# Ordering of the PSUM readers and the kept-tile stores in the layer 2 graph convolution

A Trainium2 kernel in raw Bass, reviewed for correctness before it was run.

## The reference

~~~python
import numpy as np
import jax
import jax.numpy as jnp
def _softmax(x, axis=-1):
    return jax.nn.softmax(x, axis=axis)
def _gelu(x):
    return jax.nn.gelu(x, approximate=True)
def _silu(x):
    return jax.nn.silu(x)
def _sigmoid(x):
    return jax.nn.sigmoid(x)
def _layernorm(x, axis=-1, eps=1e-5):
    m = jnp.mean(x, axis=axis, keepdims=True)
    v = jnp.var(x, axis=axis, keepdims=True)
    return (x - m) / jnp.sqrt(v + eps)
def _scatter_add(tgt, idx, src, axis=0):
    return tgt.at[idx].add(src)
def _segment_sum(src, seg, n):
    return jax.ops.segment_sum(src, seg, n)
kernel_name = 'mk_adj_resnorm_d4_adj_256_d4dc5c'
def setup_inputs(seed: int = 0):
    np.random.seed(seed)
    _w = jnp.asarray
    def _rec_inputs():
        import jax
        import jax.numpy as jnp
        _gk = jax.random.key(seed)
        x = -0.0005207 + 1.001 * jax.random.normal(jax.random.fold_in(_gk, 1), (4096, 256), jnp.float32)
        _a = jax.random.bernoulli(jax.random.fold_in(_gk, 2), 0.00390625, (4096, 4096))
        _a = jnp.logical_or(_a, jnp.swapaxes(_a, -1, -2))
        _a = jnp.logical_or(_a, jnp.eye(4096, dtype=bool))
        _af = _a.astype(jnp.float32)
        _af = _af * jax.random.uniform(jax.random.fold_in(_gk, 3), (4096, 4096), jnp.float32, 0.05, 1)
        adj = _af
        return x, adj
    x, adj = _rec_inputs()
    def _L0_gnn_setup():
        import jax, jax.numpy as jnp
        import numpy as np
        N = 8192
        DIM = 256
        HEADS = 4
        HD = DIM // HEADS
        SCALE = HD ** (-0.5)
        key = jax.random.key(seed)
        ks = jax.random.split(key, 8)
        x = jax.random.normal(ks[0], (N, DIM), dtype=jnp.float32)
        adj_matrix = jax.random.uniform(ks[1], (N, N), dtype=jnp.float32)
        attn_mask = jax.random.randint(ks[2], (N, N), 0, 2, dtype=jnp.int32)
        Wqkv = jax.random.normal(ks[3], (DIM, 3 * DIM), dtype=jnp.float32) * DIM ** (-0.5)
        bqkv = jnp.zeros((3 * DIM,), dtype=jnp.float32)
        Wout = jax.random.normal(ks[4], (DIM, DIM), dtype=jnp.float32) * DIM ** (-0.5)
        bout = jnp.zeros((DIM,), dtype=jnp.float32)
        graph_bias = jax.random.normal(ks[5], (1, 1, 1), dtype=jnp.float32) * 0.1
        return {'x': x, 'adj_matrix': adj_matrix, 'attn_mask': attn_mask, 'Wqkv': Wqkv, 'bqkv': bqkv, 'Wout': Wout, 'bout': bout, 'graph_bias': graph_bias}
    _L0_gnn_all = _L0_gnn_setup()
    _L0_gnn_in = {k: v for k, v in _L0_gnn_all.items() if k in ('Wqkv', 'bqkv', 'Wout', 'bout', 'graph_bias', )}
    del _L0_gnn_all
    def _L1_gnn_setup():
        import jax, jax.numpy as jnp
        import numpy as np
        NEG_INF = -9000000000000000.0
        NEG_SLOPE = 0.2
        key = jax.random.key(seed)
        k1, k2, k3, k4 = jax.random.split(key, 4)
        N, d_in, d_out = (8192, 256, 256)
        x = jax.random.normal(k1, (N, d_in), dtype=jnp.float32)
        adj = jax.random.randint(k2, (N, N), 0, 2).astype(jnp.float32)
        W = jax.random.normal(k3, (d_in, d_out), dtype=jnp.float32) * (1.0 / np.sqrt(d_in))
        a = jax.random.normal(k4, (2 * d_out,), dtype=jnp.float32) * (1.0 / np.sqrt(2 * d_out))
        return {'x': x, 'adj': adj, 'W': W, 'a': a}
    _L1_gnn_all = _L1_gnn_setup()
    _L1_gnn_in = {k: v for k, v in _L1_gnn_all.items() if k in ('W', 'a', )}
    del _L1_gnn_all
    def _L2_gnn_setup():
        import jax, jax.numpy as jnp
        import numpy as np
        N = 8192
        F_IN = 256
        F_OUT = 256
        key = jax.random.key(seed)
        k1, k2, k3, k4 = jax.random.split(key, 4)
        x = jax.random.normal(k1, (N, F_IN), dtype=jnp.float32)
        adj = jax.random.uniform(k2, (N, N), dtype=jnp.float32)
        bound = 1.0 / np.sqrt(F_IN)
        W = jax.random.uniform(k3, (F_OUT, F_IN), minval=-bound, maxval=bound, dtype=jnp.float32)
        b = jax.random.uniform(k4, (F_OUT,), minval=-bound, maxval=bound, dtype=jnp.float32)
        return {'x': x, 'adj': adj, 'W': W, 'b': b}
    _L2_gnn_all = _L2_gnn_setup()
    _L2_gnn_in = {k: v for k, v in _L2_gnn_all.items() if k in ('W', 'b', )}
    del _L2_gnn_all
    def _L3_gnn_setup():
        import jax, jax.numpy as jnp
        import numpy as np
        N = 8192
        F_IN = 256
        F_OUT = 256
        key = jax.random.key(seed)
        k1, k2, k3 = jax.random.split(key, 3)
        H = jax.random.normal(k1, (N, F_IN), dtype=jnp.float32)
        A_tilde = jax.random.uniform(k2, (N, N), dtype=jnp.float32)
        limit = np.sqrt(6.0 / (F_IN + F_OUT)).astype(np.float32)
        W = jax.random.uniform(k3, (F_IN, F_OUT), dtype=jnp.float32, minval=-limit, maxval=limit)
        return {'H': H, 'A_tilde': A_tilde, 'W': W}
    _L3_gnn_all = _L3_gnn_setup()
    _L3_gnn_in = {k: v for k, v in _L3_gnn_all.items() if k in ('W', )}
    del _L3_gnn_all
    return {
        "x": x,
        "adj": adj,
        "L0_gnn_Wqkv": _L0_gnn_in["Wqkv"],
        "L0_gnn_bqkv": _L0_gnn_in["bqkv"],
        "L0_gnn_Wout": _L0_gnn_in["Wout"],
        "L0_gnn_bout": _L0_gnn_in["bout"],
        "L0_gnn_graph_bias": _L0_gnn_in["graph_bias"],
        "L1_gnn_W": _L1_gnn_in["W"],
        "L1_gnn_a": _L1_gnn_in["a"],
        "L2_gnn_W": _L2_gnn_in["W"],
        "L2_gnn_b": _L2_gnn_in["b"],
        "L3_gnn_W": _L3_gnn_in["W"],
    }
def reference(x, adj, L0_gnn_Wqkv, L0_gnn_bqkv, L0_gnn_Wout, L0_gnn_bout, L0_gnn_graph_bias, L1_gnn_W, L1_gnn_a, L2_gnn_W, L2_gnn_b, L3_gnn_W):
    import jax
    import jax.numpy as jnp
    def _L0_gnn_ref(x, adj_matrix, attn_mask, Wqkv, bqkv, Wout, bout, graph_bias):
        import jax, jax.numpy as jnp
        import numpy as np
        N = 8192
        DIM = 256
        HEADS = 4
        HD = DIM // HEADS
        SCALE = HD ** (-0.5)
        n, d = x.shape
        qkv = x @ Wqkv + bqkv
        q, k, v = jnp.split(qkv, 3, axis=-1)
        def split_heads(t):
            return t.reshape(n, HEADS, HD).transpose(1, 0, 2)
        qh, kh, vh = (split_heads(q), split_heads(k), split_heads(v))
        scores = jnp.einsum('hnd,hmd->hnm', qh, kh) * SCALE
        scores = scores + graph_bias * adj_matrix[None, :, :]
        scores = jnp.where(attn_mask[None, :, :] == 0, jnp.float32(-1000000000.0), scores)
        attn = jax.nn.softmax(scores, axis=-1)
        out = jnp.einsum('hnm,hmd->hnd', attn, vh)
        out = out.transpose(1, 0, 2).reshape(n, d)
        return out @ Wout + bout
    def _L1_gnn_ref(x, adj, W, a):
        import jax, jax.numpy as jnp
        import numpy as np
        NEG_INF = -9000000000000000.0
        NEG_SLOPE = 0.2
        d_out = W.shape[1]
        Wh = x @ W
        e_src = Wh @ a[:d_out]
        e_dst = Wh @ a[d_out:]
        e = jax.nn.leaky_relu(e_src[:, None] + e_dst[None, :], NEG_SLOPE)
        N = Wh.shape[0]
        mask = (adj > 0) | jnp.eye(N, dtype=bool)
        e = jnp.where(mask, e, NEG_INF)
        alpha = jax.nn.softmax(e, axis=1)
        h = alpha @ Wh
        return h
    def _L2_gnn_ref(x, adj, W, b):
        import jax, jax.numpy as jnp
        import numpy as np
        N = 8192
        F_IN = 256
        F_OUT = 256
        rowsum = adj.sum(axis=1)
        d_inv_sqrt = jnp.power(rowsum, -0.5)
        d_inv_sqrt = jnp.where(jnp.isinf(d_inv_sqrt), 0.0, d_inv_sqrt)
        adj_norm = d_inv_sqrt[:, None] * adj * d_inv_sqrt[None, :]
        h = adj_norm @ x
        return h @ W.T + b
    def _L3_gnn_ref(H, A_tilde, W):
        import jax, jax.numpy as jnp
        import numpy as np
        N = 8192
        F_IN = 256
        F_OUT = 256
        d_inv_sqrt = jnp.sum(A_tilde, axis=1) ** (-0.5)
        A_norm = d_inv_sqrt[:, None] * A_tilde * d_inv_sqrt[None, :]
        H_next = A_norm @ H @ W
        return jax.nn.relu(H_next)
    x = _layernorm(x + _L0_gnn_ref(x, adj, adj, L0_gnn_Wqkv, L0_gnn_bqkv, L0_gnn_Wout, L0_gnn_bout, L0_gnn_graph_bias), axis=-1)
    x = _layernorm(x + _L1_gnn_ref(x, adj, L1_gnn_W, L1_gnn_a), axis=-1)
    x = _layernorm(x + _L2_gnn_ref(x, adj, L2_gnn_W, L2_gnn_b), axis=-1)
    x = _layernorm(x + _L3_gnn_ref(x, adj, L3_gnn_W), axis=-1)
    return x
_drawn_inputs = setup_inputs
def setup_inputs(seed=0):
    import zlib
    import numpy as np
    out = dict(_drawn_inputs(seed))
    spreads = {'L0_gnn_bqkv': (0.0, 0.1), 'L0_gnn_bout': (0.0, 0.1)}
    factors = {}
    for name, (base, spread) in spreads.items():
        noise = np.random.default_rng([zlib.crc32(name.encode()), seed]).standard_normal(out[name].shape)
        drawn = base * np.exp(spread * noise) if base else spread * noise
        out[name] = jnp.asarray(drawn.astype(out[name].dtype))
    for name, factor in factors.items():
        out[name] = (out[name] * factor).astype(out[name].dtype)
    return out
~~~

## The kernel before

This version failed with a data race:

~~~text
PsumBankConflict: PSUM bank conflict (core 0): DVE READ(g2_turn0) and the earlier Activation READ(g2_turn0) both use PSUM bank 0, partitions 0-31, and nothing orders them: the earlier instruction is Activation instruction #1786 and engine DVE is only synchronized with Activation instructions through #1785. Two engines may not access one 2048-byte PSUM bank within the same 32-partition quadrant at the same time, reads included and whether or not their bytes overlap (here partitions 0-127 on Activation and 0-127 on DVE): the bank is one single-ported RAM per partition and the hardware does not arbitrate. On trn2 the NEFF runs to completion and NRT reports TRAINIUM_NC_ERROR_TYPE_PSUM_COLLISION (NRT_EXEC_COMPLETED_WITH_ERR, code 1004), a colliding read can return corrupted data and a colliding Activation or DVE write is mostly dropped; measured for every pairing of a PE write, an Activation read or write and a DVE read or write in one block, clean across quadrants and across banks. Order the two with a semaphore wait, or put them on different banks. (neuron-cc's scheduler fences such pairs, in a pass concourse does not run; Tile serializes the accesses to each PSUM bank.)
Prior Instruction I-14703 : ACT Activation out=[dt.float32@g2_kept_set:[[6144, 128], [1, 512]]] in=[dt.float32@g2_turn0_set:[[512, 128], [1, 512]], 0, 1, 0] func=ActivationFunctionType.Copy  update:S[g2_tile_kept]++1
[cut]
~~~

Parts that the change does not touch are left out, as marked.

~~~python
from contextlib import ExitStack
import concourse.bass as bass
from concourse import mybir
F32 = mybir.dt.float32
F32R = mybir.dt.float32r
ALU = mybir.AluOpType
ACT = mybir.ActivationFunctionType
AX = mybir.AxisListType
P = 128
N = 4096
D = 256
H = 4
HD = D // H
NT = N // P
DH = D // P
BANK = 512
SCALE = HD ** -0.5
MASKED = -1.0e9
NO_EDGE = -9.0e15
SLOPE = 0.2
EPS = 1e-5
LOWEST = -3.0e38
# ... lines 23 to 34 left out
class Space:
# ... lines 36 to 39 left out
    def sb(self, name, shape, dtype=F32):
        return self.ctx.enter_context(self.nc.sbuf_tensor(f"{self.phase}_{name}", shape, dtype))
    def ps(self, name, shape=(P, BANK)):
        return self.ctx.enter_context(self.nc.psum_tensor(f"{self.phase}_{name}", list(shape), F32))
    def sem(self, name):
        if self.cleared:
            return self.cleared.pop()
        made = self.nc.alloc_semaphore(f"{self.phase}_{name}")
# ... lines 48 to 93 left out
def layer0_keys_values(nc, x, Wqkv, bqkv, kT, v_heads, value_stored):
    CT = 4
    CN = CT * P
    CHUNKS = N // CN
    x_tiles = tiles_of(x)
    w_rows = tiles_of(Wqkv)
    with ExitStack() as ctx:
# ... lines 101 to 123 left out
        WEIGHT_LOADS = 2 * DH + 1 + 2 * H + 1
# ... lines 125 to 226 left out
def layer0_attention(nc, x, adj, Wqkv, bqkv, Wout, bout, graph_bias, kT, v_heads, x1, x1_stored):
    CT = 2
    CN = CT * P
    CHUNKS = N // CN
    PIECE = 1024
    PIECES = N // PIECE
    BEATS = CT * PIECES
    GROUP = NT // BEATS
    CHUNK_BEATS = H * BEATS
    AHEAD = 14
    EXP_AHEAD = 5
    BP = 512
    BIAS_LOAD = 10
    BIAS_BEATS = (12, 14, 15, 17, 18, 20, 21, 23)
    UNITS = H * CHUNKS
    x_tiles, adj_tiles, x1_tiles, w_rows = tiles_of(x), tiles_of(adj), tiles_of(x1), tiles_of(Wqkv)
    with ExitStack() as ctx:
# ... lines 244 to 296 left out
        CONST_LOADS = 2 * DH + 2 + 2 * H + 1 + 1
# ... lines 298 to 513 left out
        def _(dve):
# ... lines 515 to 517 left out
            HALVES = PIECE // BP
# ... lines 519 to 612 left out
def layer1_values(nc, x1, W, a, wh_hi, wh_lo, minus_src, dst_row, cleared):
    CT = 4
    CN = CT * P
    CHUNKS = N // CN
# ... lines 617 to 737 left out
class Aggregator:
    CT = 4
    CN = CT * P
    CHUNKS = N // CN
    STEPS = NT
    RING = 4
    LAG = 3
    def __init__(self, space, values_hi, values_lo, ident):
        self.values_hi, self.values_lo, self.ident = values_hi, values_lo, ident
        self.hi = space.sb("hi", [P, self.RING, self.CN], F32R)
        self.lo = space.sb("lo", [P, self.RING, self.CN], F32R)
        self.outT = space.sb("outT", [P, DH, self.CN])
        self.turn_bank = [space.ps(f"turn{i}") for i in range(self.RING)]
        self.out_bank = [space.ps(f"out{i}") for i in range(DH)]
        self.turned = space.sem("turned")
# ... lines 753 to 756 left out
    def turn(self, pe, c, step, weights):
        g, slot = self.STEPS * c + step, step % self.RING
        wait(pe, self.lo_ready, g - self.RING + 1)
        for t, block in enumerate(weights):
            last = pe.transpose(self.turn_bank[slot][:, t * P:(t + 1) * P], block, self.ident[:])
        last.then_inc(self.turned, 1)
    def multiply(self, pe, c, step, m):
        slot = step % self.RING
        pe.wait_ge(self.lo_ready, self.STEPS * c + step + 1)
        for half in range(DH):
            if step == 0:
                wait(pe, self.outT_ready[half], c)
            at = slice(m * D + half * P, m * D + (half + 1) * P)
            first, final = step == 0, step == self.STEPS - 1
            pe.matmul(self.out_bank[half][:], self.values_hi[:, at], self.hi[:, slot, :], start=first, stop=False)
            pe.matmul(self.out_bank[half][:], self.values_hi[:, at], self.lo[:, slot, :], start=False, stop=False)
# ... lines 773 to 775 left out
    def read_hi(self, act, c, step):
        g, slot = self.STEPS * c + step, step % self.RING
        act.wait_ge(self.turned, g + 1)
        wait(act, self.multiplied, g - self.RING + 1)
        act.activation(self.hi[:, slot, :], self.turn_bank[slot][:], ACT.Copy).then_inc(self.hi_ready, 1)
    def read_lo(self, dve, c, step):
        g, slot = self.STEPS * c + step, step % self.RING
        dve.wait_ge(self.hi_ready, g + 1)
        dve.tensor_tensor(self.lo[:, slot, :], self.turn_bank[slot][:], self.hi[:, slot, :].bitcast(F32),
                          ALU.subtract).then_inc(self.lo_ready, 1)
    def keep_out(self, eng, copy, half, c, out_used):
        eng.wait_ge(self.multiplied, self.STEPS * (c + 1))
        wait(eng, out_used, c)
        copy(self.outT[:, half, :], self.out_bank[half][:]).then_inc(self.outT_ready[half], 1)
# ... lines 790 to 795 left out
def layer1_attention(nc, x1, adj, wh_hi, wh_lo, minus_src, dst_row, inv_deg2, inv_deg3, x2, x2_stored, cleared):
    CT, CN, CHUNKS, STEPS, LAG = Aggregator.CT, Aggregator.CN, Aggregator.CHUNKS, Aggregator.STEPS, Aggregator.LAG
    UNITS = 4
    UC = N // UNITS
    US = UC // P
    ITEMS = UNITS * CT
    SLOTS = 6
    FIRST_SLOT = (0, 2)
    TURN_SLOTS = ((2, 3, 0, 1), (2, 3, 4, 5))
    LOAD_SLOTS = ((0, 1, 2, 3), (4, 5, 2, 3))
    adj_tiles, x1_tiles, x2_tiles = tiles_of(adj), tiles_of(x1), tiles_of(x2)
    with ExitStack() as ctx:
# ... lines 808 to 852 left out
        POOL_ITEMS = [(n, t) for n in range(UNITS - 1) for t in (2, 3)]
        DVE_ITEMS = [(n, t) for n in range(UNITS) for t in range(CT) if (n, t) not in POOL_ITEMS]
# ... lines 855 to 873 left out
        def _(sync):
            def load(i, k, n):
                c = 2 * i + k
                slot = LOAD_SLOTS[k][n]
                if slot in (2, 3):
                    wait_apart(sync, ag.turned, STEPS * (c - 1) + US * (slot - 1), passed_sync)
                else:
                    wait_apart(sync, ag.turned, STEPS * (c - 1), passed_sync)
                q = quarter(k, slot)
                sync.dma_start(unit[:, slot, :, :], adj_tiles[:, bass.ds(c * CT, CT), q * UC:(q + 1) * UC])\
# ... lines 884 to 941 left out
        def _(pe):
# ... lines 943 to 955 left out
            def body(i, last):
                for k in range(2):
                    c = 2 * i + k
                    has_before = not (isinstance(c, int) and c == 0)
                    for step in range(STEPS):
                        n, col = step // US, step % US * P
                        slot = TURN_SLOTS[k][n]
# ... lines 963 to 967 left out
                        elif has_before:
                            ag.multiply(pe, c - 1, STEPS + step - LAG, column_tile(1 - k, STEPS + step - LAG))
                        if step == 6 and has_before:
                            back(c - 1)
            paired_chunks(pe, body)
            for step in range(STEPS - LAG, STEPS):
                ag.multiply(pe, CHUNKS - 1, step, column_tile(1, step))
            back(CHUNKS - 1)
        @block.scalar
        def _(act):
# ... lines 978 to 1002 left out
            def body(i, last):
                for k in range(2):
                    c = 2 * i + k
                    more = not (last and k == 1)
                    has_before = not (isinstance(c, int) and c == 0)
                    for step in range(STEPS):
                        ag.read_hi(act, c, step)
                        if step == 2 and has_before:
# ... lines 1011 to 1015 left out
                        for n, start in enumerate((8, 12, 16, 24)):
                            if more and step in (start, start + 1):
                                for t in range(2):
                                    add_rows(*following(i, k), n, 2 * (step - start) + t)
                        if more and step == STEPS - 1:
                            for t in range(CT):
                                exponentials(*following(i, k), 0, t)
# ... lines 1023 to 1025 left out
        def _(dve):
# ... lines 1027 to 1099 left out
            MASKS = {9: [(0, 0), (0, 1)], 13: [(1, 0), (1, 1)], 18: [(2, 0), (2, 1)],
                     26: [(3, 0), (3, 1)], 27: [(3, 2), (3, 3)]}
            MAXIMA = {10: [(0, 0)], 11: [(0, 1)], 14: [(1, 0)], 15: [(1, 1)], 16: [(0, 2)], 17: [(0, 3)],
                      19: [(2, 0)], 20: [(2, 1)], 22: [(1, 2)], 23: [(1, 3)], 28: [(3, 0), (3, 1)],
                      29: [(3, 2), (3, 3)], 30: [(2, 2), (2, 3)]}
            def body(i, last):
                for k in range(2):
                    c = 2 * i + k
                    more = not (last and k == 1)
                    has_before = not (isinstance(c, int) and c == 0)
                    nxt = following(i, k)
                    for step in range(STEPS):
                        ag.read_lo(dve, c, step)
                        if step == 2 and has_before:
                            ag.keep_out(dve, dve.tensor_copy, 1, c - 1, out_back)
                        if step <= 5:
                            for t in range(2):
                                item = 2 * step + t
                                logits(i, k, 1 + item // CT, item % CT)
                        if step == 7 and has_before:
                            add_out(c - 1)
                        if step == 12:
                            if has_before:
                                ln.normalise(dve, y, c - 1)
                            invert_sums(c)
                        if not more:
                            continue
                        if step == 8:
                            start_rows(c + 1)
                        for n, t in MASKS.get(step, ()):
                            masks(*nxt, n, t)
                        for n, t in MAXIMA.get(step, ()):
                            read_max(*nxt, n, t)
                        if step == 27:
                            add_row_parts(c + 1)
                        if step == 30:
                            make_shift(c + 1)
                        if step == 31:
                            for t in range(CT):
                                logits(*nxt, 0, t)
            paired_chunks(dve, body)
            ag.keep_out(dve, dve.tensor_copy, 1, CHUNKS - 1, out_back)
            add_out(CHUNKS - 1)
            ln.normalise(dve, y, CHUNKS - 1)
def clear(nc, semaphores):
    with nc.Block() as block:
        @block.gpsimd
        def _(pool):
            for semaphore in semaphores:
                pool.sem_clear(semaphore)
def scaled_rows(nc, phase, x, inv_deg, rows_hi, rows_lo, cleared=None):
    CT = 4
    CHUNKS = NT // CT
    x_tiles = tiles_of(x)
    with ExitStack() as ctx:
        sp = Space(nc, ctx, phase, cleared)
        xs = sp.sb("xs", [P, 2, CT, D])
        scaled = sp.sb("scaled", [P, 2, CT * D])
        x_loaded = [sp.sem(f"x_loaded{k}") for k in range(2)]
        row_scaled = [sp.sem(f"row_scaled{k}") for k in range(2)]
        hi_ready = sp.sem("hi_ready")
        lo_ready = [sp.sem(f"lo_ready{k}") for k in range(2)]
        block = ctx.enter_context(nc.Block())
        @block.sync
        def _(sync):
            for u in range(CHUNKS):
                k = u % 2
                wait(sync, row_scaled[k], CT * (u // 2))
                sync.dma_start(xs[:, k, :, :], x_tiles[:, u * CT:(u + 1) * CT, :]).then_inc(x_loaded[k], 16)
        @block.scalar
        def _(act):
            for u in range(CHUNKS):
                k = u % 2
                act.wait_ge(row_scaled[k], CT * (u // 2 + 1))
                act.activation(rows_hi[:, u * CT * D:(u + 1) * CT * D], scaled[:, k, :], ACT.Copy).then_inc(hi_ready, 1)
        @block.vector
        def _(dve):
            def split(u):
                k = u % 2
                at = slice(u * CT * D, (u + 1) * CT * D)
                dve.wait_ge(hi_ready, u + 1)
                dve.tensor_tensor(rows_lo[:, at], scaled[:, k, :], rows_hi[:, at].bitcast(F32), ALU.subtract)\
                   .then_inc(lo_ready[k], 1)
            for u in range(CHUNKS):
                k = u % 2
                dve.wait_ge(x_loaded[k], 16 * (u // 2 + 1))
                wait(dve, lo_ready[k], u // 2)
                for t in range(CT):
                    dve.tensor_scalar(scaled[:, k, t * D:(t + 1) * D], xs[:, k, t, :],
                                      inv_deg[:, u * CT + t:u * CT + t + 1], None, ALU.mult).then_inc(row_scaled[k], 1)
                if u:
                    split(u - 1)
            split(CHUNKS - 1)
def graph_convolution(nc, phase, x, adj, W, b, inv_deg, rows_hi, rows_lo, x_next, next_stored, adjT, adjT_stored):
    CT, CN, CHUNKS, STEPS, LAG = Aggregator.CT, Aggregator.CN, Aggregator.CHUNKS, Aggregator.STEPS, Aggregator.LAG
    UNITS = 4
    UC = N // UNITS
    US = UC // P
    KEPT = 4
    SETS = STEPS // KEPT
    KEEP_SLOTS = 3
    adj_tiles, x_tiles, next_tiles, w_rows = tiles_of(adj), tiles_of(x), tiles_of(x_next), tiles_of(W)
    with ExitStack() as ctx:
        sp = Space(nc, ctx, phase)
        unit = sp.sb("unit", [P, UNITS, CT, UC])
        ident = sp.sb("ident", [P, P])
        kept = sp.sb("kept", [P, KEEP_SLOTS, KEPT * CN])
        w_in = sp.sb("w_in", [P, DH, D])
        w = sp.sb("w", [P, DH, D])
        b_rows = sp.sb("b_rows", [P, D])
        y = sp.sb("y", [P, CT, D])
        relu = sp.sb("relu", [P, CT, D])
        scale = sp.sb("scale", [P, CT])
        ag = Aggregator(sp, rows_hi, rows_lo, ident)
        ln = LayerNorm(sp, CT)
        rows_bank = [sp.ps(f"rows{i}") for i in range(2)]
        ident_made = sp.sem("ident_made")
        const_loaded = sp.sem("const_loaded")
        w_turned = sp.sem("w_turned")
        w_ready = sp.sem("w_ready")
        adj_loaded = [sp.sem(f"adj_loaded{i}") for i in range(UNITS)]
        tile_kept = sp.sem("tile_kept")
        y_loaded = sp.sem("y_loaded")
        projected = sp.sem("projected")
        scale_ready = sp.sem("scale_ready")
        relu_ready = sp.sem("relu_ready")
        bias_added = sp.sem("bias_added")
        y_ready = sp.sem("y_ready")
        block = ctx.enter_context(nc.Block())
        CONST_LOADS = 2
        @block.sync
        def _(sync):
            def load(c, q):
                wait(sync, ag.turned, STEPS * (c - 1) + US * (q + 1))
                sync.dma_start(unit[:, q, :, :], adj_tiles[:, bass.ds(c * CT, CT), q * UC:(q + 1) * UC])\
                    .then_inc(adj_loaded[q], 16)
            def store(c, n, slot):
                g = SETS * c + n
                sync.wait_ge(tile_kept, KEPT * (g + 1))
                sync.dma_start(adjT[:, bass.ds(g * KEPT * CN, KEPT * CN)], kept[:, slot, :]).then_inc(adjT_stored, 16)
            sync.dma_start(w_in[:], w_rows).then_inc(const_loaded, 16)
            sync.dma_start(b_rows[:], b.rearrange("(o d) -> o d", o=1).to_broadcast([P, D])).then_inc(const_loaded, 16)
            for q in range(UNITS):
                load(0, q)
            def body(i, last):
                for k in range(2):
                    c = 2 * i + k
                    wait(sync, next_stored, 16 * c)
                    sync.dma_start(y[:], x_tiles[:, bass.ds(c * CT, CT), :]).then_inc(y_loaded, 16)
                    for n in range(SETS):
                        if not (last and k == 1) and n % 2 == 1:
                            load(c + 1, n // 2)
                        store(c, n, n % KEEP_SLOTS)
            paired_chunks(sync, body)
            sync.wait_ge(next_stored, 16 * CHUNKS)
            sync.wait_ge(adjT_stored, 16 * SETS * CHUNKS)
        @block.gpsimd
        def _(pool):
            make_identity(pool, ident, ident_made)
            ln.constants(pool)
            def finish(c):
                ln.power(pool, c)
                pool.wait_ge(ln.norm_done, CT * (c + 1))
                pool.dma_start(next_tiles[:, bass.ds(c * CT, CT), :], y[:]).then_inc(next_stored, 16)
            finish(0)
            with pool.Fori(1, CHUNKS) as c:
                finish(c)
        @block.tensor
        def _(pe):
            pe.wait_ge(ident_made, 2)
            pe.wait_ge(const_loaded, 16 * CONST_LOADS)
            for half in range(DH):
                for out in range(DH):
                    last = pe.transpose(rows_bank[half][:, out * P:(out + 1) * P],
                                        w_in[:, out, half * P:(half + 1) * P], ident[:])
                last.then_inc(w_turned, 1)
            pe.wait_ge(w_ready, DH)
            def project(c):
                for half in range(DH):
                    pe.wait_ge(ag.outT_ready[half], c + 1)
                wait(pe, y_ready, c)
                for t in range(CT):
                    for half in range(DH):
                        last = pe.matmul(rows_bank[t // 2][:, t % 2 * D:(t % 2 + 1) * D],
                                         ag.outT[:, half, t * P:(t + 1) * P], w[:, half, :],
                                         start=half == 0, stop=half == DH - 1)
                last.then_inc(projected, 1)
            def body(i, last):
                for k in range(2):
                    c = 2 * i + k
                    has_before = not (isinstance(c, int) and c == 0)
                    for step in range(STEPS):
                        q, col = step // US, step % US * P
                        if step % US == 0:
                            pe.wait_ge(adj_loaded[q], 16 * (c + 1))
                        wait(pe, tile_kept, STEPS * c + step - ag.RING + 1)
                        ag.turn(pe, c, step, [unit[:, q, t, col:col + P] for t in range(CT)])
                        if step >= LAG:
                            ag.multiply(pe, c, step - LAG, step - LAG)
                        elif has_before:
                            ag.multiply(pe, c - 1, STEPS + step - LAG, STEPS + step - LAG)
                        if step == 6 and has_before:
                            project(c - 1)
            paired_chunks(pe, body)
            for step in range(STEPS - LAG, STEPS):
                ag.multiply(pe, CHUNKS - 1, step, step)
            project(CHUNKS - 1)
        @block.scalar
        def _(act):
            def copy(out, in_):
                return act.activation(out, in_, ACT.Copy)
            def keep_tile(c, step):
                n, part = step // KEPT, step % KEPT
                if part == 0:
                    wait(act, adjT_stored, 16 * (SETS * c + n - KEEP_SLOTS + 1))
                act.activation(kept[:, n % KEEP_SLOTS, part * CN:(part + 1) * CN], ag.turn_bank[step % ag.RING][:], ACT.Copy)\
                   .then_inc(tile_kept, 1)
            def body(i, last):
                for k in range(2):
                    c = 2 * i + k
                    has_before = not (isinstance(c, int) and c == 0)
                    for step in range(STEPS):
                        ag.read_hi(act, c, step)
                        keep_tile(c, step)
                        if step == 2 and has_before:
                            ag.keep_out(act, copy, 0, c - 1, projected)
            paired_chunks(act, body)
            ag.keep_out(act, copy, 0, CHUNKS - 1, projected)
        @block.vector
        def _(dve):
            dve.wait_ge(const_loaded, 16 * CONST_LOADS)
            for half in range(DH):
                dve.wait_ge(w_turned, half + 1)
                dve.tensor_copy(w[:, half, :], rows_bank[half][:, 0:D]).then_inc(w_ready, 1)
            def add_rows(c):
                dve.wait_ge(projected, c + 1)
                dve.wait_ge(y_loaded, 16 * (c + 1))
                dve.tensor_copy(scale[:], inv_deg[:, bass.ds(c * CT, CT)]).then_inc(scale_ready, 1)
                dve.wait_ge(scale_ready, c + 1)
                for t in range(CT):
                    rows = rows_bank[t // 2][:, t % 2 * D:(t % 2 + 1) * D]
                    dve.scalar_tensor_tensor(out=relu[:, t, :], in0=rows, scalar=scale[:, t:t + 1], in1=b_rows[:],
                                             op0=ALU.mult, op1=ALU.add).then_inc(relu_ready, 1)
                dve.wait_ge(relu_ready, CT * (c + 1))
                dve.tensor_tensor(y[:], y[:], relu[:], ALU.add).then_inc(y_ready, 1)
                dve.wait_ge(y_ready, c + 1)
                ln.statistics(dve, y, c)
            def body(i, last):
                for k in range(2):
                    c = 2 * i + k
                    has_before = not (isinstance(c, int) and c == 0)
                    for step in range(STEPS):
                        ag.read_lo(dve, c, step)
                        if step == 2 and has_before:
                            ag.keep_out(dve, dve.tensor_copy, 1, c - 1, projected)
                        if step == 9 and has_before:
                            add_rows(c - 1)
                        if step == 13 and has_before:
                            ln.normalise(dve, y, c - 1)
            paired_chunks(dve, body)
            ag.keep_out(dve, dve.tensor_copy, 1, CHUNKS - 1, projected)
            add_rows(CHUNKS - 1)
            ln.normalise(dve, y, CHUNKS - 1)
def turned_convolution(nc, phase, x, adjT, W, inv_deg, rows_hi, rows_lo, x_next, next_stored):
    CT, CN, CHUNKS, STEPS = Aggregator.CT, Aggregator.CN, Aggregator.CHUNKS, Aggregator.STEPS
    KEPT = 4
    SETS = STEPS // KEPT
    PAIR = 2
    PAIRS = STEPS // PAIR
    RING = 4
    x_tiles, next_tiles, w_rows = tiles_of(x), tiles_of(x_next), tiles_of(W)
    with ExitStack() as ctx:
        sp = Space(nc, ctx, phase)
        tiles = sp.sb("tiles", [P, SETS, KEPT * CN])
        hi = sp.sb("hi", [P, RING, PAIR * CN], F32R)
        lo = sp.sb("lo", [P, RING, PAIR * CN], F32R)
        w = sp.sb("w", [P, DH, D])
        outT = sp.sb("outT", [P, DH, CN])
        y = sp.sb("y", [P, CT, D])
        relu = sp.sb("relu", [P, CT, D])
        scale = sp.sb("scale", [P, CT])
        ln = LayerNorm(sp, CT)
        out_bank = [[sp.ps(f"out{k}_{i}") for i in range(DH)] for k in range(2)]
        rows_bank = [sp.ps(f"rows{i}") for i in range(2)]
        const_loaded = sp.sem("const_loaded")
        tiles_loaded = [sp.sem(f"tiles_loaded{n}") for n in range(SETS)]
        hi_ready = sp.sem("hi_ready")
        lo_ready = sp.sem("lo_ready")
        multiplied = sp.sem("multiplied")
        outT_ready = [sp.sem(f"outT_ready{i}") for i in range(DH)]
        y_loaded = sp.sem("y_loaded")
        projected = sp.sem("projected")
        scale_ready = sp.sem("scale_ready")
        relu_ready = sp.sem("relu_ready")
        y_ready = sp.sem("y_ready")
        block = ctx.enter_context(nc.Block())
        @block.sync
        def _(sync):
            def load(c, n):
                wait(sync, lo_ready, PAIRS * (c - 1) + (n + 1) * KEPT // PAIR)
                sync.dma_start(tiles[:, n, :], adjT[:, bass.ds((SETS * c + n) * KEPT * CN, KEPT * CN)])\
                    .then_inc(tiles_loaded[n], 16)
            sync.dma_start(w[:], w_rows).then_inc(const_loaded, 16)
            for n in range(SETS):
                load(0, n)
            def body(i, last):
                for k in range(2):
                    c = 2 * i + k
                    wait(sync, next_stored, 16 * c)
                    sync.dma_start(y[:], x_tiles[:, bass.ds(c * CT, CT), :]).then_inc(y_loaded, 16)
                    if not (last and k == 1):
                        for n in range(SETS):
                            load(c + 1, n)
            paired_chunks(sync, body)
            sync.wait_ge(next_stored, 16 * CHUNKS)
        @block.gpsimd
        def _(pool):
            ln.constants(pool)
            def finish(c):
                ln.power(pool, c)
                pool.wait_ge(ln.norm_done, CT * (c + 1))
                pool.dma_start(next_tiles[:, bass.ds(c * CT, CT), :], y[:]).then_inc(next_stored, 16)
            finish(0)
            with pool.Fori(1, CHUNKS) as c:
                finish(c)
        @block.tensor
        def _(pe):
            pe.wait_ge(const_loaded, 16)
            def multiply(c, k, pair):
                slot = pair % RING
                pe.wait_ge(lo_ready, PAIRS * c + pair + 1)
                for part in range(PAIR):
                    m = PAIR * pair + part
                    block_hi = hi[:, slot, part * CN:(part + 1) * CN]
                    block_lo = lo[:, slot, part * CN:(part + 1) * CN]
                    first, final = m == 0, m == STEPS - 1
                    for half in range(DH):
                        if first:
                            wait(pe, outT_ready[half], c - 1)
                        at = slice(m * D + half * P, m * D + (half + 1) * P)
                        bank = out_bank[k][half]
                        pe.matmul(bank[:], rows_hi[:, at], block_hi, start=first, stop=False)
                        pe.matmul(bank[:], rows_hi[:, at], block_lo, start=False, stop=False)
                        last = pe.matmul(bank[:], rows_lo[:, at], block_hi, start=False, stop=final)
                last.then_inc(multiplied, 1)
            def project(c):
                for half in range(DH):
                    pe.wait_ge(outT_ready[half], c + 1)
                wait(pe, y_ready, c)
                for t in range(CT):
                    for half in range(DH):
                        last = pe.matmul(rows_bank[t // 2][:, t % 2 * D:(t % 2 + 1) * D],
                                         outT[:, half, t * P:(t + 1) * P], w[:, half, :],
                                         start=half == 0, stop=half == DH - 1)
                last.then_inc(projected, 1)
            def body(i, last):
                for k in range(2):
                    c = 2 * i + k
                    has_before = not (isinstance(c, int) and c == 0)
                    for pair in range(PAIRS):
                        multiply(c, k, pair)
                        if pair == 2 and has_before:
                            project(c - 1)
            paired_chunks(pe, body)
            project(CHUNKS - 1)
        def keep_out(eng, copy, half, c, k):
            eng.wait_ge(multiplied, PAIRS * (c + 1))
            wait(eng, projected, c)
            copy(outT[:, half, :], out_bank[k][half][:]).then_inc(outT_ready[half], 1)
        @block.scalar
        def _(act):
            def copy(out, in_):
                return act.activation(out, in_, ACT.Copy)
            def body(i, last):
                for k in range(2):
                    c = 2 * i + k
                    has_before = not (isinstance(c, int) and c == 0)
                    for pair in range(PAIRS):
                        g, n = PAIRS * c + pair, pair * PAIR // KEPT
                        act.wait_ge(tiles_loaded[n], 16 * (c + 1))
                        wait(act, multiplied, g - RING + 1)
                        part = pair * PAIR % KEPT * CN
                        act.activation(hi[:, pair % RING, :], tiles[:, n, part:part + PAIR * CN], ACT.Copy)\
                           .then_inc(hi_ready, 1)
                        if pair == 1 and has_before:
                            keep_out(act, copy, 0, c - 1, 1 - k)
            paired_chunks(act, body)
            keep_out(act, copy, 0, CHUNKS - 1, 1)
        @block.vector
        def _(dve):
            def add_rows(c):
                dve.wait_ge(projected, c + 1)
                dve.wait_ge(y_loaded, 16 * (c + 1))
                dve.tensor_copy(scale[:], inv_deg[:, bass.ds(c * CT, CT)]).then_inc(scale_ready, 1)
                dve.wait_ge(scale_ready, c + 1)
                for t in range(CT):
                    rows = rows_bank[t // 2][:, t % 2 * D:(t % 2 + 1) * D]
                    dve.tensor_scalar(relu[:, t, :], rows, scale[:, t:t + 1], 0.0, ALU.mult, ALU.max)\
                       .then_inc(relu_ready, 1)
                dve.wait_ge(relu_ready, CT * (c + 1))
                dve.tensor_tensor(y[:], y[:], relu[:], ALU.add).then_inc(y_ready, 1)
                dve.wait_ge(y_ready, c + 1)
                ln.statistics(dve, y, c)
            def body(i, last):
                for k in range(2):
                    c = 2 * i + k
                    has_before = not (isinstance(c, int) and c == 0)
                    for pair in range(PAIRS):
                        g, n = PAIRS * c + pair, pair * PAIR // KEPT
                        dve.wait_ge(hi_ready, g + 1)
                        part = pair * PAIR % KEPT * CN
                        dve.tensor_tensor(lo[:, pair % RING, :], tiles[:, n, part:part + PAIR * CN],
                                          hi[:, pair % RING, :].bitcast(F32), ALU.subtract).then_inc(lo_ready, 1)
                        if pair == 1 and has_before:
                            keep_out(dve, dve.tensor_copy, 1, c - 1, 1 - k)
                        if pair == 5 and has_before:
                            add_rows(c - 1)
                        if pair == 7 and has_before:
                            ln.normalise(dve, y, c - 1)
            paired_chunks(dve, body)
            keep_out(dve, dve.tensor_copy, 1, CHUNKS - 1, 1)
            add_rows(CHUNKS - 1)
            ln.normalise(dve, y, CHUNKS - 1)
def build(nc, x, adj, Wqkv, bqkv, Wout, bout, graph_bias, W1, a1, W2, b2, W3, out):
    v_heads = nc.dram_tensor("v_heads", [H, P, NT, HD], F32, kind="Internal").ap()
    x1 = nc.dram_tensor("x1", [N, D], F32, kind="Internal").ap()
    x2 = nc.dram_tensor("x2", [N, D], F32, kind="Internal").ap()
    x3 = nc.dram_tensor("x3", [N, D], F32, kind="Internal").ap()
    adjT = nc.dram_tensor("adjT", [P, N * N // P], F32, kind="Internal").ap()
    value_stored = [nc.alloc_semaphore(f"value_stored{k}") for k in range(2)]
    x1_stored, x2_stored = nc.alloc_semaphore("x1_stored"), nc.alloc_semaphore("x2_stored")
    x3_stored, out_stored = nc.alloc_semaphore("x3_stored"), nc.alloc_semaphore("out_stored")
    adjT_stored = nc.alloc_semaphore("adjT_stored")
    with ExitStack() as ctx:
        kT = ctx.enter_context(nc.sbuf_tensor("kT", [P, H, N], F32R))
        layer0_keys_values(nc, x, Wqkv, bqkv, kT, v_heads, value_stored)
        used = layer0_attention(nc, x, adj, Wqkv, bqkv, Wout, bout, graph_bias, kT, v_heads, x1, x1_stored)
    clear(nc, used)
    with ExitStack() as ctx:
        inv_deg2 = ctx.enter_context(nc.sbuf_tensor("inv_deg2", [P, NT], F32))
        inv_deg3 = ctx.enter_context(nc.sbuf_tensor("inv_deg3", [P, NT], F32))
        values_hi = ctx.enter_context(nc.sbuf_tensor("values_hi", [P, NT * D], F32R))
        values_lo = ctx.enter_context(nc.sbuf_tensor("values_lo", [P, NT * D], F32R))
        with ExitStack() as inner:
            minus_src = inner.enter_context(nc.sbuf_tensor("minus_src", [P, NT], F32))
            dst_row = inner.enter_context(nc.sbuf_tensor("dst_row", [P, N], F32))
            layer1_values(nc, x1, W1, a1, values_hi, values_lo, minus_src, dst_row, used)
            layer1_attention(nc, x1, adj, values_hi, values_lo, minus_src, dst_row, inv_deg2, inv_deg3, x2, x2_stored, used)
# ... lines 1548 to 1552 left out
_INPUTS = ["x", "adj", "L0_gnn_Wqkv", "L0_gnn_bqkv", "L0_gnn_Wout", "L0_gnn_bout", "L0_gnn_graph_bias",
           "L1_gnn_W", "L1_gnn_a", "L2_gnn_W", "L2_gnn_b", "L3_gnn_W"]
def kernel(**inputs):
# ... lines 1556 to 1560 left out
    for name in _INPUTS:
        a = np.ascontiguousarray(inputs[name])
        arrays[f"in_{name}"] = a
        args.append(nc.dram_tensor(f"in_{name}", a.shape, mybir.dt.from_np(a.dtype), kind="ExternalInput").ap())
    out = nc.dram_tensor("out", [N, D], F32, kind="ExternalOutput").ap()
# ... lines 1566 to 1569 left out
~~~

## The change

Layer 2 turns each adjacency tile on the PE. ScalarE reads the turned bank twice, once for the rounded high part and once to keep the tile for layer 3, and VectorE reads it for the low part. The change puts VectorE's read after ScalarE's second read by waiting on `tile_kept`. The PE's own wait on `tile_kept` is dropped, because `lo_ready` now implies that both ScalarE reads are over.

~~~diff
--- before.py
+++ after.py
@@ -1291,9 +1291,8 @@
                     for step in range(STEPS):
                         q, col = step // US, step % US * P
                         if step % US == 0:
                             pe.wait_ge(adj_loaded[q], 16 * (c + 1))
-                        wait(pe, tile_kept, STEPS * c + step - ag.RING + 1)
                         ag.turn(pe, c, step, [unit[:, q, t, col:col + P] for t in range(CT)])
                         if step >= LAG:
                             ag.multiply(pe, c, step - LAG, step - LAG)
                         elif has_before:
@@ -1348,8 +1347,9 @@
                 for k in range(2):
                     c = 2 * i + k
                     has_before = not (isinstance(c, int) and c == 0)
                     for step in range(STEPS):
+                        wait(dve, tile_kept, STEPS * c + step + 1)
                         ag.read_lo(dve, c, step)
                         if step == 2 and has_before:
                             ag.keep_out(dve, dve.tensor_copy, 1, c - 1, projected)
                         if step == 9 and has_before:
~~~

## The check

The check is the build for the chip, then a run in the instruction-level simulator with its race detector on. The run must end, and the outputs must be finite and agree with the reference within bounds. The ways it can end:

A. it passes
B. a data race: two accesses to the same memory (SBUF, PSUM or DRAM) that nothing orders, a PSUM bank conflict among them
C. a semaphore race: a wait that different increments can meet, or an increment or clear that is not ordered with a wait and can change what the wait sees
D. deadlock or hang: instructions wait on each other for ever, whether the build finds the cycle, the simulator stops, or the run times out
E. NaN or inf turns up in an output or on the way
F. wrong values: finite, but they differ from the reference by more than the check allows
G. a read of memory that was never written or still holds another tile's data, or an access out of bounds
H. the build refuses the kernel: no space, an operand or instruction that the hardware rules do not allow, or a check of the builder such as low-precision accumulation
I. the chip stops the program with an error

## The review, before the run

**Turn banks (the edited place).** ScalarE runs `read_hi(g)` and then `keep_tile(g)`. VectorE now waits for `tile_kept >= STEPS * c + step + 1`, so its read of the bank follows both. The PE's `wait(pe, self.lo_ready, g - self.RING + 1)` covers lo(g-4), and through it keep(g-4) and hi(g-4). Dropping the PE wait is sound, and the reported conflict is closed. `tile_kept` has one incrementer, 32 per chunk, matching the wait.

**Other PSUM.** Four turn, two out and two rows banks make eight. `out_bank` is guarded by `multiplied` and `outT_ready`, and `rows_bank` by `w_ready`, `projected` and `y_ready`. These are safe.

**Loads.** `load(c+1, q)` waits for `turned >= 32c + 8(q+1)`, and each quarter has its own `adj_loaded[q]`. `y_loaded` and `next_stored` have one DMA in flight each. These are safe. Shapes and SBUF space are unchanged from a version that built.

**`adjT_stored` (least trust).** Every store of a kept set adds 16 to this one semaphore, and SP never waits for one store before issuing the next. ScalarE waits at partial counts: `wait(act, adjT_stored, 16 * (SETS * c + n - KEEP_SLOTS + 1))`.

In chunk 0 the first real wait is at n=3, step 12, for 16, meaning store 0. Store 1 needs only `tile_kept >= 8` and `turned >= 8`. Store 2 needs `tile_kept >= 12`. Both can be in flight before that wait.

The Trainium skill's page "DMA: Bandwidth & Descriptors" says completion is not FIFO per issuing engine. It adds that two DMAs in flight on one semaphore can fill each other's count. The wait for 16 can therefore be met by increments of store 1 or 2 while store 0 still reads slot 0. Other multi-buffered DMAs in view (`x_loaded[k]`, `adj_loaded[q]`, `tiles_loaded[n]`) have one semaphore per slot.

**`kept` slots across a chunk edge.** The slot is `n % KEEP_SLOTS`, with `SETS` = 8 and three slots, so the rotation restarts each chunk. Set 6 of chunk 0 uses slot 0, and set 0 of chunk 1 uses slot 0 again, two sets later.

The wait there is 16·(8+0-2) = 96, which covers stores 0 to 5 only. Store 6 may still be reading slot 0 when ScalarE overwrites it. Likewise n=1 waits for 112 (stores 0 to 6) and overwrites slot 1, which store 7 reads. Even with stores completing in order this is a data race, at step 0 of chunk 1.

**Progress.** At the start of chunk 1, SP runs `wait(sync, next_stored, 16 * c)`, which is 16. That needs `ln.normalise(dve, y, 0)`, which VectorE reaches at step 13 of chunk 1.

ScalarE at step 12 (n=3) waits for `adjT_stored >= 16·9 = 144`, but chunk 0 supplies only 128. The ninth store is `store(1, 0)`, behind SP's blocked wait. `tile_kept` stops at 44, and VectorE's new wait at step 12 wants 45.

So SP waits for Pool, Pool for VectorE, VectorE for ScalarE and ScalarE for SP. The old order had the same cycle, since `read_lo` at step 13 needed the next `read_hi`. The earlier conflict hid it.

**Order of failure.** The ambiguous wait comes at chunk 0, step 12. The slot race comes at chunk 1, step 0, and the hang at chunk 1, step 12. The first is reported if the detector treats stores on one queue as unordered in completion. If it treats them as ordered, the slot race comes first. The hang shows first only if both are missed.

**Numerics.** The hi/lo split and the accumulation flags are untouched. No fault seen.

A 0.02, B 0.28, C 0.42, D 0.24, E 0.01, F 0.01, G 0.01, H 0.01, I 0.00

Forecast: C

## The result

The version failed with a semaphore race.

~~~text
SemaphoreRace: Activation (I-14561) waits for semaphore $106 adjT_stored >= 16, which can be met by SP (I-11538) (incremented it to 16) and also by SP (I-11544) (incremented it to 48): on hardware the wait may pass after either.
~~~

## The repair

A later version passed the same check. Against the failing version:

~~~diff
--- before.py
+++ after.py
@@ -1191,19 +1191,19 @@
                     split(u - 1)
             split(CHUNKS - 1)
 def graph_convolution(nc, phase, x, adj, W, b, inv_deg, rows_hi, rows_lo, x_next, next_stored, adjT, adjT_stored):
     CT, CN, CHUNKS, STEPS, LAG = Aggregator.CT, Aggregator.CN, Aggregator.CHUNKS, Aggregator.STEPS, Aggregator.LAG
     UNITS = 4
     UC = N // UNITS
     US = UC // P
     KEPT = 4
     SETS = STEPS // KEPT
-    KEEP_SLOTS = 3
+    KEEP_SLOTS = 4
     adj_tiles, x_tiles, next_tiles, w_rows = tiles_of(adj), tiles_of(x), tiles_of(x_next), tiles_of(W)
     with ExitStack() as ctx:
         sp = Space(nc, ctx, phase)
         unit = sp.sb("unit", [P, UNITS, CT, UC])
         ident = sp.sb("ident", [P, P])
         kept = sp.sb("kept", [P, KEEP_SLOTS, KEPT * CN])
         w_in = sp.sb("w_in", [P, DH, D])
         w = sp.sb("w", [P, DH, D])
         b_rows = sp.sb("b_rows", [P, D])
@@ -1230,35 +1230,36 @@
         @block.sync
         def _(sync):
             def load(c, q):
                 wait(sync, ag.turned, STEPS * (c - 1) + US * (q + 1))
                 sync.dma_start(unit[:, q, :, :], adj_tiles[:, bass.ds(c * CT, CT), q * UC:(q + 1) * UC])\
                     .then_inc(adj_loaded[q], 16)
             def store(c, n, slot):
                 g = SETS * c + n
                 sync.wait_ge(tile_kept, KEPT * (g + 1))
-                sync.dma_start(adjT[:, bass.ds(g * KEPT * CN, KEPT * CN)], kept[:, slot, :]).then_inc(adjT_stored, 16)
+                sync.dma_start(adjT[:, bass.ds(g * KEPT * CN, KEPT * CN)], kept[:, slot, :]).then_inc(adjT_stored[slot], 16)
             sync.dma_start(w_in[:], w_rows).then_inc(const_loaded, 16)
             sync.dma_start(b_rows[:], b.rearrange("(o d) -> o d", o=1).to_broadcast([P, D])).then_inc(const_loaded, 16)
             for q in range(UNITS):
                 load(0, q)
             def body(i, last):
                 for k in range(2):
                     c = 2 * i + k
                     wait(sync, next_stored, 16 * c)
                     sync.dma_start(y[:], x_tiles[:, bass.ds(c * CT, CT), :]).then_inc(y_loaded, 16)
                     for n in range(SETS):
                         if not (last and k == 1) and n % 2 == 1:
                             load(c + 1, n // 2)
                         store(c, n, n % KEEP_SLOTS)
             paired_chunks(sync, body)
             sync.wait_ge(next_stored, 16 * CHUNKS)
-            sync.wait_ge(adjT_stored, 16 * SETS * CHUNKS)
+            for slot in range(KEEP_SLOTS):
+                sync.wait_ge(adjT_stored[slot], 16 * SETS // KEEP_SLOTS * CHUNKS)
         @block.gpsimd
         def _(pool):
             make_identity(pool, ident, ident_made)
             ln.constants(pool)
             def finish(c):
                 ln.power(pool, c)
                 pool.wait_ge(ln.norm_done, CT * (c + 1))
                 pool.dma_start(next_tiles[:, bass.ds(c * CT, CT), :], y[:]).then_inc(next_stored, 16)
             finish(0)
@@ -1304,19 +1305,19 @@
                 ag.multiply(pe, CHUNKS - 1, step, step)
             project(CHUNKS - 1)
         @block.scalar
         def _(act):
             def copy(out, in_):
                 return act.activation(out, in_, ACT.Copy)
             def keep_tile(c, step):
                 n, part = step // KEPT, step % KEPT
                 if part == 0:
-                    wait(act, adjT_stored, 16 * (SETS * c + n - KEEP_SLOTS + 1))
+                    wait(act, adjT_stored[n % KEEP_SLOTS], 16 * (SETS // KEEP_SLOTS * c + n // KEEP_SLOTS))
                 act.activation(kept[:, n % KEEP_SLOTS, part * CN:(part + 1) * CN], ag.turn_bank[step % ag.RING][:], ACT.Copy)\
                    .then_inc(tile_kept, 1)
             def body(i, last):
                 for k in range(2):
                     c = 2 * i + k
                     has_before = not (isinstance(c, int) and c == 0)
                     for step in range(STEPS):
                         ag.read_hi(act, c, step)
                         keep_tile(c, step)
@@ -1523,19 +1524,19 @@
 def build(nc, x, adj, Wqkv, bqkv, Wout, bout, graph_bias, W1, a1, W2, b2, W3, out):
     v_heads = nc.dram_tensor("v_heads", [H, P, NT, HD], F32, kind="Internal").ap()
     x1 = nc.dram_tensor("x1", [N, D], F32, kind="Internal").ap()
     x2 = nc.dram_tensor("x2", [N, D], F32, kind="Internal").ap()
     x3 = nc.dram_tensor("x3", [N, D], F32, kind="Internal").ap()
     adjT = nc.dram_tensor("adjT", [P, N * N // P], F32, kind="Internal").ap()
     value_stored = [nc.alloc_semaphore(f"value_stored{k}") for k in range(2)]
     x1_stored, x2_stored = nc.alloc_semaphore("x1_stored"), nc.alloc_semaphore("x2_stored")
     x3_stored, out_stored = nc.alloc_semaphore("x3_stored"), nc.alloc_semaphore("out_stored")
-    adjT_stored = nc.alloc_semaphore("adjT_stored")
+    adjT_stored = [nc.alloc_semaphore(f"adjT_stored{k}") for k in range(4)]
     with ExitStack() as ctx:
         kT = ctx.enter_context(nc.sbuf_tensor("kT", [P, H, N], F32R))
         layer0_keys_values(nc, x, Wqkv, bqkv, kT, v_heads, value_stored)
         used = layer0_attention(nc, x, adj, Wqkv, bqkv, Wout, bout, graph_bias, kT, v_heads, x1, x1_stored)
     clear(nc, used)
     with ExitStack() as ctx:
         inv_deg2 = ctx.enter_context(nc.sbuf_tensor("inv_deg2", [P, NT], F32))
         inv_deg3 = ctx.enter_context(nc.sbuf_tensor("inv_deg3", [P, NT], F32))
         values_hi = ctx.enter_context(nc.sbuf_tensor("values_hi", [P, NT * D], F32R))
~~~

## Which parts matter

Each of these was run through the same check:

- only the part of the repair at lines 1200 to 1200 (from `KEEP_SLOTS = 3`) of the failing version: failed with a semaphore race, as before
- the repair without its part at lines 1200 to 1200 (from `KEEP_SLOTS = 3`) of the failing version: failed with a data race ("RaceCondition: Single-core race (core 0) / WRITE(g2_kept) without proper synchronization with prior op READ(g2_kept) that updates adjT_stored0 to 48, but this WRITE only waited on adjT_stored0 >= 32. The prior op is SDMA packets on HWDGE queue of SP (qSPDynamicHW) engines 0,1,2,3,4,5,6,7,8,9,10,11,12,13,14,15 (#321 on engine 0). / Prior Instruction I-11556 :  SP DMACopy wait:S[g2_tile_kept]>=28 out=[dt.float32@adjT_set+12288:[[131072, 128], [1, 2048]]] in=[dt.float32@g2_kept_set:[[6144, 128], [1, 2048]]] queue=qSPDynamicHW mode=Copy oob_is_err=True cce_o")

## Why

**The fault.** All stores of kept sets share one semaphore, and ScalarE waits on it for partial counts. `store` issues each DMA with `.then_inc(adjT_stored, 16)`. Before filling a slot again, `keep_tile` runs `wait(act, adjT_stored, 16 * (SETS * c + n - KEEP_SLOTS + 1))`.

**How the message arises, chunk 0.** With `KEEP_SLOTS = 3` the targets are -32, -16 and 0 for n = 0, 1, 2. At n = 3, step 12, the target is 16, which is the number in the message. It is meant to say that store 0 has finished reading slot 0.

By then ScalarE has kept twelve tiles. SP's stores 0, 1 and 2 wait for `tile_kept` of 4, 8 and 12. The `load(1, 0)` that precedes store 1 needs only `turned >= 8`. So all three stores may be in flight, and store 3, which needs 16, cannot be.

In issue order they bring the semaphore to 16, 32 and 48. The message names the increments to 16 and to 48, which by this count are stores 0 and 2. Increments from stores 1 and 2 can meet the wait while store 0 still reads slot 0. The Trainium skill's page "DMA: Bandwidth & Descriptors" says just this of two DMAs in flight on one semaphore. Why the tool names 48 and not 32 is not shown.

The reviewed change did not create this. The same store and wait stand in the earlier version, which stopped at the PSUM bank conflict. The change closed that conflict: its wait `wait(dve, tile_kept, STEPS * c + step + 1)` is untouched by the repair, and the repaired version passes.

**The repair.** Two parts are needed, and the runs show that neither is enough alone.

- One semaphore per slot: the list in `build`, `.then_inc(adjT_stored[slot], 16)`, the indexed wait in `keep_tile`, and the final loop of waits on SP. This removes the reported race. With four slots, store 4 is the next user of slot 0. It needs `tile_kept >= 20`, so it follows tiles that ScalarE writes only after `adjT_stored[0] >= 16` has passed. Only store 0 can meet that wait. This is a cure. `KEEP_SLOTS = 4` alone still failed with a semaphore race.
- `KEEP_SLOTS = 4`. Three does not divide `SETS` = 8, so `n % KEEP_SLOTS` restarts at each chunk: set 6 and the next chunk's set 0 both use slot 0. With per-slot semaphores but three slots, chunk 1's n = 0 waits for 16 · (2 · 1 + 0) = 32. Chunk 0 stored slot 0 three times (n = 0, 3, 6), reaching 48. The tool reported exactly that: a write that waited for 32 against a read that brings the semaphore to 48. The prior store's offset 12288 is 6 · 4 · 512, and its wait of 28 is 4 · 7, so it is store 6. With four slots each slot is stored twice a chunk, and `SETS // KEEP_SLOTS * c + n // KEEP_SLOTS` is exact. The final wait is 256 per slot, for 16 stores.

**Not settled by a run.** The failing version's own wait at that chunk edge is 96, which covers stores 0 to 5 and again misses store 6; its run stopped earlier.

By reading, it would also hang in chunk 1 (not run). SP stands at `wait(sync, next_stored, 16 * c)`, before `store(1, 0)`. ScalarE stands at step 12, waiting for 144 when chunk 0 supplies 128. VectorE stands at step 12, waiting for `tile_kept` 45 when it is 44, and `ln.normalise` comes at step 13. SP needs Pool's store, Pool needs VectorE, VectorE needs ScalarE, and ScalarE needs `store(1, 0)`. Four slots remove the cycle, because chunk 1's first wait for one of its own stores then falls at step 16.

## On a chip

It would do harm on a chip: the wait can pass early, and ScalarE can then overwrite a slot of `kept` that a store is still reading, so wrong adjacency tiles can reach `adjT`; layer 3 would read them only if the run got past the hang described above. This rests on the Trainium skill's page "DMA: Bandwidth & Descriptors", which reports stale data on trn2 from two in-flight DMAs sharing a semaphore, and on the code; no chip run is shown.

## The review in hindsight

The review was right in letter and cause. The deciding step was counting which stores SP can release before ScalarE's first real wait: 16 at n = 3, step 12, with stores 1 and 2 needing only `tile_kept` of 8 and 12. That is the wait in the tool's message, and store 2 is the one that reaches 48.

It also looked past the edited lines, accepting the moved waits as sound and giving the least trust to `adjT_stored`, which the diff does not touch.

Its second finding, the slot reuse across the chunk edge, was borne out, with per-slot waits in place of the shared one, by the run of the repair without `KEEP_SLOTS = 4`, where store 6 is the prior read. Its third, the hang in chunk 1, agrees with the code but no run reached it.

It left open which report would come first, depending on whether the detector takes stores on one queue as ordered. The run settled that for this wait: their increments on the one semaphore are not. No real flaw shows.

## What to carry to other kernels

When a ring of buffers is drained by DMAs, list how many of them can be in flight when a partial-count wait is reached. If more than one shares the semaphore, the count does not say which has landed, so use one semaphore per slot. Check also that the number of slots divides the number of uses per outer trip; if not, a slot index taken within the trip restarts at the trip's edge and the wait counts can miss the last user. When a fix clears one report of a checker, re-read the whole phase, since the earlier stop can hide older faults.
